# A change to a kernel

A Trainium2 kernel in Tile for eight cores. Each change is traced through the code before it is run; then its result is given, and at the end why.

## The inputs

From the reference program:

~~~python
kernel_name = 'mk_adj_resnorm_d1_adj_r2_e8f7cf'
~~~

The reference program's inputs, by name, type and shape, before any split over the cores:

~~~text
x: bfloat16 [32, 256, 384]
adj: bfloat16 [32, 256, 256]
L0_gnn_wq: bfloat16 [384, 384]
L0_gnn_bq: bfloat16 [384]
L0_gnn_wk: bfloat16 [384, 384]
L0_gnn_bk: bfloat16 [384]
L0_gnn_wv: bfloat16 [384, 384]
L0_gnn_bv: bfloat16 [384]
L0_gnn_wo: bfloat16 [384, 384]
L0_gnn_bo: bfloat16 [384]
L0_gnn_w1: bfloat16 [384, 1536]
L0_gnn_b1: bfloat16 [1536]
L0_gnn_w2: bfloat16 [1536, 384]
L0_gnn_b2: bfloat16 [384]
L0_gnn_alpha1: bfloat16 [384]
L0_gnn_gamma1: bfloat16 [384]
L0_gnn_alpha2: bfloat16 [384]
L0_gnn_gamma2: bfloat16 [384]
~~~

## The kernel

This version passes the check below.

~~~python
import concourse.bass as bass
from concourse import mybir
from concourse.libnrt import PhysicalAddress, get_fabric, logical_to_physical_core_id
BF = mybir.dt.bfloat16
F32 = mybir.dt.float32
ACT = mybir.ActivationFunctionType
ALU = mybir.AluOpType
NB, T, D, H, DH, F = 4, 256, 384, 8, 48, 1536
TOK = NB * T
SCALE = DH ** -0.5
def input_shard_spec():
    c = ("core_a", "core_b", "hbm")
    return {"x": (c, None, None), "adj": (c, None, None)}
def kernel(tc, ins, outs):
    nc = tc.nc
    out = outs[0]
    g = {k[7:]: v for k, v in ins.items() if k.startswith("L0_gnn_")}
    x, adj = ins["x"], ins["adj"]
    xf = x[:, :, :].rearrange("b t d -> (b t) d")
    with (
        tc.sbuf_pool(name="const", bufs=1) as cp,
        tc.sbuf_pool(name="work", bufs=2) as wp,
        tc.psum_pool(name="psA", bufs=2) as psA,
        tc.psum_pool(name="psB", bufs=2) as psB,
        tc.psum_pool(name="psT", bufs=2) as psT,
    ):
        xt = cp.tile([128, 8, D], BF, name="xt")
        wqk = wp.tile([128, 2, 3, D], BF, name="wqk", tag="pT")
        wq, wk = wqk[:, 0], wqk[:, 1]
        wv = cp.tile([128, 3, D], BF, name="wv")
        wo = cp.tile([128, 3, D], BF, name="wo")
        w1 = cp.tile([128, 3, F], BF, name="w1")
        w2 = cp.tile([128, 12, D], BF, name="w2")
        ad = wp.tile([128, NB, 2, T], BF, name="ad", tag="pT")
        R = cp.tile([8, 128], BF, name="R")
        R2 = cp.tile([18, 128], BF, name="R2")
        warm = cp.tile([128, 512], BF, name="warm")
        eps = cp.tile([128, 2], F32, name="eps")
        ident = cp.tile([128, 128], BF, name="ident")
        ones = cp.tile([128, 128], BF, name="ones")
        wqp = cp.tile([128, 3, H, 64], BF, name="wqp")
        wkp = cp.tile([128, 3, H, 64], BF, name="wkp")
        va = cp.tile([128, 8, H, 50], BF, name="va")
        mhalf = cp.tile([128, 2], F32, name="mhalf")
        kw = {k: g[k][:, :].rearrange("(c p) f -> p c f", p=128) for k in ("wq", "wk", "wv", "wo", "w1", "w2")}
        xk = xf.rearrange("(n p) d -> p n d", p=128)
        nc.vector.memset(warm[:], 0.0)
        nc.vector.memset(R[:], 0.0)
        nc.gpsimd.memset(ones[:], 1.0)
        nc.sync.dma_start(out=xt[:, 0:4], in_=xk[:, 0:4])
        nc.scalar.dma_start(out=wq, in_=kw["wq"])
        nc.sync.dma_start(out=wk, in_=kw["wk"])
        nc.gpsimd.affine_select(out=ident[:], in_=ones[:], compare_op=ALU.is_equal, fill=0.0,
                                base=0, pattern=[[-1, 128]], channel_multiplier=1)
        for i, v_ in enumerate(("bq", "bk")):
            nc.scalar.dma_start(out=R[4 * i:4 * i + 4, :].rearrange("q (j e) -> q j e", j=2)[:, :, 0:DH],
                                in_=g[v_][:].rearrange("(q j d) -> q j d", q=4, j=2))
        for (v_, a, n) in (("bv", 8, 3), ("gamma1", 11, 3), ("b1", 14, 12)):
            nc.gpsimd.dma_start(out=R2[a - 8:a - 8 + n, :], in_=g[v_][:].rearrange("(n p) -> n p", p=128))
        nc.sync.dma_start(out=wv[:], in_=kw["wv"])
        nc.sync.dma_start(out=ad[:, 0:2], in_=adj[0:2, :, :].rearrange("b (n p) k -> p b n k", p=128))
        nc.sync.dma_start(out=xt[:, 4:8], in_=xk[:, 4:8])
        nc.sync.dma_start(out=ad[:, 2:4], in_=adj[2:4, :, :].rearrange("b (n p) k -> p b n k", p=128))
        nc.sync.dma_start(out=wo[:], in_=kw["wo"])
        rows = {}
        def load_row(v_):
            t_ = cp.tile([128, D], BF, name="r_" + v_)
            nc.sync.dma_start(out=t_[:], in_=g[v_][:].unsqueeze(0).broadcast_to([128, D]))
            rows[v_] = t_
        for v_ in ("bo", "alpha1", "gamma1", "b2"):
            load_row(v_)
        nc.sync.dma_start(out=w1[:], in_=kw["w1"])
        for v_ in ("alpha2", "gamma2"):
            load_row(v_)
        nc.sync.dma_start(out=w2[:], in_=kw["w2"])
        nc.vector.memset(wqp[:, :, :, DH:64], 0.0)
        nc.vector.memset(wkp[:, :, :, DH:64], 0.0)
        nc.vector.memset(va[:, :, :, DH:DH + 1], 1.0)
        nc.vector.memset(mhalf[:], -0.5)
        nc.vector.memset(eps[:, 0:1], 1e-6)
        nc.vector.memset(eps[:, 1:2], 1e-5)
        nc.vector.tensor_copy(wqp[:, :, :, 0:DH], wq.rearrange("p c (h e) -> p c h e", h=H))
        nc.vector.tensor_copy(wkp[:, :, :, 0:DH], wk.rearrange("p c (h e) -> p c h e", h=H))
        cols = cp.tile([128, 8], F32, name="cols")
        cols2 = cp.tile([128, 18], F32, name="cols2")
        bqs = cp.tile([128, 4], F32, name="bqs")
        bvb = cp.tile([128, 3, 128], BF, name="bvb")
        def warm_up(k):
            pw = psA.tile([128, 2, 512], F32, name="s")
            for i in range(k):
                nc.tensor.matmul(pw[:, i % 2, :], warm[:, 0:128], warm[:], start=True, stop=True)
        def columns1():
            ptr = psT.tile([128, 8], BF, name="tp")
            nc.tensor.transpose(ptr[:], R[:], ident[0:8, 0:8])
            nc.vector.tensor_copy(cols[:], ptr[:])
            nc.vector.tensor_scalar(bqs[:], cols[:, 0:4], SCALE, None, ALU.mult)
        def columns2():
            ptr = psT.tile([128, 18], BF, name="tp")
            nc.tensor.transpose(ptr[:], R2[:], ident[0:18, 0:18])
            nc.vector.tensor_copy(cols2[:], ptr[:])
            nc.vector.tensor_copy(bvb[:], ptr[:, 0:3].unsqueeze(2).broadcast_to([128, 3, 128]))
        qT = wp.tile([128, 4, TOK], BF, name="qT", tag="hT")
        kT = wp.tile([128, 4, TOK], BF, name="kT", tag="hT")
        ea = [cp.tile([128, 2, T], BF, name=f"ea{b}") for b in range(NB)]
        sums = cp.tile([128, 8, H], F32, name="sums")
        xT = [cp.tile([128, 3, 512], BF, name=f"xT{i}") for i in range(2)]
        x1T = [cp.tile([128, 3, 512], BF, name=f"x1T{i}") for i in range(2)]
        x1b = [cp.tile([128, D], BF, name=f"x1b{i}") for i in range(8)]
        xb = [cp.tile([128, D], BF, name=f"xb{i}") for i in range(8)]
        xg = [cp.tile([128, D], BF, name=f"xg{i}") for i in range(8)]
        every = cp.tile([128, 56, D], BF, name="every")
        mine = cp.tile([128, 8, D], BF, name="mine")
        rbo = cp.tile([128, D], BF, name="rbo")
        g1b = cp.tile([128, D], BF, name="g1b")
        def rstd(ssq, n, scale, eps):
            v_ = wp.tile([128, n], F32, name="rv")
            nc.gpsimd.tensor_scalar(v_[:], ssq, scale, eps, ALU.mult, ALU.add)
            r_ = wp.tile([128, n], F32, name="rr")
            nc.gpsimd.tensor_tensor(r_[:], v_[:], mhalf[:, 0:n], ALU.pow)
            return r_
        def rstd_act(ssq, scale, which):
            v_ = wp.tile([128, 1], F32, name="rv")
            nc.scalar.activation(v_[:], ssq, ACT.Sqrt, bias=eps[:, which:which + 1], scale=scale)
            r_ = wp.tile([128, 1], F32, name="rr")
            nc.vector.reciprocal(r_[:], v_[:])
            return r_
        def x_transpose(n):
            pt = psT.tile([128, 3, 128], BF, name="tp")
            for c in range(3):
                nc.tensor.transpose(pt[:, c, :], xt[:, n, c * 128:(c + 1) * 128], ident[:])
            dst = xT[n // 4][:, :, (n % 4) * 128:(n % 4 + 1) * 128]
            if n % 2:
                nc.scalar.copy(dst, pt[:])
            else:
                nc.vector.tensor_copy(dst, pt[:])
        def adj_transpose(b):
            pa = psT.tile([128, 2, 2, 128], BF, name="tp")
            for kt in range(2):
                for qt in range(2):
                    nc.tensor.transpose(pa[:, kt, qt, :], ad[:, b, qt, kt * 128:(kt + 1) * 128], ident[:])
            nc.scalar.activation(ea[b][:], pa[:].rearrange("p k n t -> p k (n t)"), ACT.Exp)
        def qk(hf, pr, evacuate=True):
            ps = psA.tile([128, 2, 512], F32, name="s")
            for i, w_ in enumerate((wqp, wkp)):
                for c in range(3):
                    nc.tensor.matmul(ps[:, i, :], w_[:, c, 2 * pr:2 * pr + 2, :].rearrange("p h e -> p (h e)"),
                                     xT[hf][:, c, :], start=(c == 0), stop=(c == 2))
            if evacuate:
                qk_evacuate(hf, pr, ps)
            return ps
        def qk_evacuate(hf, pr, ps):
            ts = slice(hf * 512, (hf + 1) * 512)
            nc.scalar.activation(qT[:, pr, ts], ps[:, 0, :], ACT.Identity, bias=bqs[:, pr:pr + 1], scale=SCALE)
            nc.vector.tensor_scalar(kT[:, pr, ts], ps[:, 1, :], cols[:, 4 + pr:5 + pr], None, ALU.add)
        def vproj(n):
            ps = psB.tile([128, D], F32, name="mm")
            for c in range(3):
                nc.tensor.matmul(ps[:], xT[n // 4][:, c, (n % 4) * 128:(n % 4 + 1) * 128], wv[:, c, :],
                                 start=(c == 0), stop=(c == 2))
            nc.vector.tensor_copy(va[:, n, :, 0:DH], ps[:].rearrange("p (h e) -> p h e", h=H))
        pTs = {}
        def scores(b, pr):
            if pr == 0:
                pTs[b] = wp.tile([128, H, 2, T], BF, name="pT", tag="pT")
            ps = psA.tile([128, 2, 512], F32, name="s")
            for kt in range(2):
                for j in range(2):
                    nc.tensor.matmul(ps[:, j, kt * 256:(kt + 1) * 256],
                                     kT[64 * j:64 * j + 64, pr, b * T + kt * 128: b * T + kt * 128 + 128],
                                     qT[64 * j:64 * j + 64, pr, b * T:(b + 1) * T], start=True, stop=True)
            e_ = wp.tile([128, 2, 512], BF, name="e_")
            nc.scalar.activation(e_[:], ps[:], ACT.Exp)
            nc.vector.tensor_tensor(pTs[b][:, 2 * pr:2 * pr + 2].rearrange("p j k t -> p j (k t)"), e_[:],
                                    ea[b][:].rearrange("p k t -> p (k t)").unsqueeze(1).broadcast_to([128, 2, 512]),
                                    ALU.mult)
        ctxs, xns = {}, {}
        def pv(n):
            b, qt = n // 2, n % 2
            pc = psB.tile([128, H, 49], F32, name="mm")
            for h in range(H):
                for kt in range(2):
                    nc.tensor.matmul(pc[:, h, :], pTs[b][:, h, kt, qt * 128:(qt + 1) * 128],
                                     va[:, 2 * b + kt, h, 0:49], start=(kt == 0), stop=(kt == 1))
            nc.vector.tensor_copy(sums[:, n, :], pc[:, :, 48])
            rs = wp.tile([128, H], F32, name="rs")
            nc.vector.reciprocal(rs[:], sums[:, n, :])
            ctxs[n] = wp.tile([128, H, DH], BF, name="ctx")
            nc.vector.tensor_tensor(ctxs[n][:], pc[:, :, 0:DH], rs[:].unsqueeze(2).broadcast_to([128, H, DH]), ALU.mult)
        def ctx_transpose(n):
            pt = psT.tile([128, 3, 128], BF, name="tp")
            c2 = ctxs[n][:].rearrange("p h e -> p (h e)")
            for c in range(3):
                nc.tensor.transpose(pt[:, c, :], c2[:, c * 128:(c + 1) * 128], ident[:])
            ctxs[n] = wp.tile([128, 3, 128], BF, name="ctxT")
            nc.scalar.copy(ctxs[n][:], pt[:])
        def wo_norm(n):
            po = psB.tile([128, D], F32, name="mm")
            for c in range(3):
                nc.tensor.matmul(po[:], ctxs[n][:, c, :], wo[:, c, :], start=(c == 0), stop=(c == 2))
            y = wp.tile([128, D], F32, name="y")
            nc.vector.tensor_tensor(y[:], po[:], xb[n][:], ALU.add)
            sq = wp.tile([128, D], BF, name="sq")
            ssq = wp.tile([128, 1], F32, name="ssq")
            nc.scalar.activation(sq[:], y[:], ACT.Square, accum_out=ssq[:])
            r_ = rstd(ssq[:], 1, 1.0 / D, 1e-6)
            xns[n] = wp.tile([128, D], BF, name="xn")
            nc.vector.scalar_tensor_tensor(xns[n][:], y[:], r_[:], rows["alpha1"][:], ALU.mult, ALU.mult)
            nc.gpsimd.tensor_tensor(x1b[n][:], xns[n][:], g1b[:], ALU.add)
        def x1_transpose(n):
            pt = psT.tile([128, 3, 128], BF, name="tp")
            for c in range(3):
                nc.tensor.transpose(pt[:, c, :], xns[n][:, c * 128:(c + 1) * 128], ident[:])
            nc.vector.tensor_tensor(x1T[n // 4][:, :, (n % 4) * 128:(n % 4 + 1) * 128], pt[:],
                                    cols2[:, 3:6].unsqueeze(2).broadcast_to([128, 3, 128]), ALU.add)
        hTs = {}
        def ff1(hf, m2):
            if m2 == 0:
                hTs[hf] = wp.tile([128, 12, 512], BF, name="hT", tag="hT")
            ps = psA.tile([128, 2, 512], F32, name="s")
            for j in range(2):
                m = 2 * m2 + j
                for c in range(3):
                    nc.tensor.matmul(ps[:, j, :], w1[:, c, m * 128:(m + 1) * 128], x1T[hf][:, c, :],
                                     start=(c == 0), stop=(c == 2))
                nc.scalar.activation(hTs[hf][:, m, :], ps[:, j, :], ACT.Silu, bias=cols2[:, 6 + m:7 + m])
        def residual_g(n):
            nc.gpsimd.tensor_tensor(xg[n][:], xt[:, n], rows["gamma2"][:], ALU.add)
        def ff2(n):
            hf, i = n // 4, n % 4
            pz = psB.tile([128, D], F32, name="mm")
            for m in range(12):
                nc.tensor.matmul(pz[:], hTs[hf][:, m, i * 128:(i + 1) * 128], w2[:, m, :], start=(m == 0), stop=(m == 11))
            y2 = wp.tile([128, D], F32, name="y2")
            nc.vector.tensor_tensor(y2[:], pz[:], x1b[n][:], ALU.add)
            sq = wp.tile([128, D], BF, name="sq")
            ssq = wp.tile([128, 1], F32, name="ssq")
            nc.scalar.activation(sq[:], y2[:], ACT.Square, accum_out=ssq[:])
            r_ = rstd_act(ssq[:], 1.0 / D, 0) if hf else rstd(ssq[:], 1, 1.0 / D, 1e-6)
            v1 = wp.tile([128, D], F32, name="v1")
            nc.vector.tensor_tensor(v1[:], y2[:], rows["alpha2"][:], ALU.mult)
            v = wp.tile([128, D], F32, name="v")
            nc.vector.scalar_tensor_tensor(v[:], v1[:], r_[:], xg[n][:], ALU.mult, ALU.add)
            st = wp.tile([128, 6], F32, name="st")
            nc.vector.bn_stats(st[:], v[:])
            mv = wp.tile([128, 2], F32, name="mv")
            nc.vector.bn_aggr(mv[:], st[:])
            r2 = rstd_act(mv[:, 1:2], 1.0, 1) if hf else rstd(mv[:, 1:2], 1, 1.0, 1e-5)
            nc.vector.tensor_scalar(mine[:, n, :], v[:], mv[:, 0:1], r2[:], ALU.subtract, ALU.mult)
        def row_const():
            pr_ = psB.tile([128, D], F32, name="mm")
            for c in range(3):
                nc.tensor.matmul(pr_[:], bvb[:, c, :], wo[:, c, :], start=(c == 0), stop=(c == 2))
            nc.vector.tensor_tensor(rbo[:], pr_[:], rows["bo"][:], ALU.add)
            nc.gpsimd.tensor_tensor(g1b[:], rows["gamma1"][:], rows["b2"][:], ALU.add)
        def residual_b(n):
            nc.gpsimd.tensor_tensor(xb[n][:], xt[:, n], rbo[:], ALU.add)
        steps = """
        WU12 XT0 XT1 XT2 XT3 QC AT0 QK01 S00 QK02 S01 AT1 QK03 S02 VP0 S03 VP1 S10 VP2 S11 VP3 S12 AT2 AT3 S13
        RC RB0 RB1 XT4 XT5 PV0 XT6 PV1 XT7 QK10 CT0 CT1 RB2 RB3 QK11 WO0 S20 WO1 QK12 PV2 S21 PV3 XN0 QK13 XN1
        RB4 RB5 S22 CT2 CT3 VP4 S23 WO2 VP5 WO3 S30 VP6 VP7 S31 RB6 RB7 XN2 S32 XN3 PV4 S33 PV5
        FA00 CT4 CT5 FA01 WO4 WO5 PV6 FA02 PV7 RG0 RG1 XN4 FA03 XN5 CT6 CT7 FA04 WO6 FA05 WO7 RG2 RG3 FB0 XN6 FB1
        XN7 RG4 RG5 FB2 FB3 RG6 RG7 FA10 FA11 FA12 FA13 FA14 FA15 FB4 FB5 FB6 FB7
        """.split()
        def qk_first():
            ps = qk(0, 0, False)
            columns1()
            columns2()
            qk_evacuate(0, 0, ps)
        call = dict(QC=qk_first, WU=warm_up, XT=x_transpose, AT=adj_transpose, QK=qk, S=scores, VP=vproj, PV=pv, CT=ctx_transpose, WO=wo_norm,
                    XN=x1_transpose, FA=ff1, FB=ff2, RC=row_const, RB=residual_b, RG=residual_g)
        def run(names):
            for st_ in names:
                k = st_.rstrip("0123456789")
                arg = st_[len(k):]
                call[k](*([int(arg)] if k == "WU" else (int(c) for c in arg)))
        ov = out[:, :, :].rearrange("(r b) (t p) d -> r p (b t) d", b=NB, p=128)
        fabric = get_fabric()
        pieces = ((0, 4), (4, 6), (6, 7), (7, 8))
        def exchange(cc, which):
            for arm in tc.SwitchCoreId([mybir.EngineType.Pool, mybir.EngineType.SP]):
                rank = arm.logical % 8
                first = arm.logical - rank
                def address(r):
                    return PhysicalAddress.from_phys(logical_to_physical_core_id(first + r, arm.node_id_4),
                                                     node_id=arm.node_id_4)
                def mask(r):
                    me, to = address(r), address(0)
                    return fabric.reachable_engines(me.rid, int(me.se_id), to.rid, int(to.se_id))
                for gi in which:
                    lo, hi = pieces[gi]
                    w = hi - lo
                    if rank:
                        to = address(0)
                        cc.remote_dma(every[:, lo * 7 + (rank - 1) * w: lo * 7 + rank * w, :], mine[:, lo:hi, :],
                                      remote_sem=cc.sems[gi], pid=to.pnc, routing_id=to.rid, dma_engine_mask=mask(rank))
                    else:
                        nc.sync.dma_start(out=ov[0, :, lo:hi], in_=mine[:, lo:hi, :])
                        if gi == 0:
                            cc.wait_entry_barrier(synchronizes=[every[:]])
                        cc.wait_inc(cc.sems[gi], sum(bin(mask(r)).count("1") for r in range(1, 8)), acquire=[every[:]])
                        got = every[:, lo * 7:hi * 7].rearrange("p (r t) d -> p r t d", t=w)
                        for t in range(w):
                            nc.sync.dma_start(out=ov[1:8, :, lo + t].rearrange("r p d -> p r d"), in_=got[:, :, t])
        cut = steps.index("FA12")
        with tc.collective(replica_groups=[list(range(8))], shared_outs=[every[:]], sems=len(pieces)) as cc:
            with tc.manual_schedule(engines={mybir.EngineType.PE}):
                run(steps[:cut])
            exchange(cc, [0])
            with tc.manual_schedule(engines={mybir.EngineType.PE}):
                run(steps[cut:])
            exchange(cc, [1, 2, 3])
~~~

## The check

Each version is built for the chip and then run in the instruction-level simulator with its race detector on. The run must end, and the outputs must be finite and agree with the reference within bounds. A version can fail by a data race, a semaphore race, a deadlock, NaN or inf, wrong values, a read of memory that it has not written, or a refusal by the build. The simulator fills memory that was never written with NaN and refuses most reads of bytes that still belong to an earlier tile. Tile gives a tile its slot at its first write; tiles of one tag take their slots in the order in which the code first writes them, while other ready work may be reordered; a deadlock over slots is found when the kernel is built. The race detector takes semaphore waits and drains, with what follows from them, as order. Queue order serves between TensorE's matmuls and transposes, except in the row-tile case below; on another engine it does not order a compute instruction's write after an earlier compute instruction's read, whatever the distance. It also counts as data races, when nothing orders them, two engines on one PSUM bank and 32-partition quadrant, reads included; two matmuls from different row tiles of one tiling mode into one bank and quadrant; and two Pool instructions in which different Q7 cores both read or both write the same 16 partitions, the cores being counted from each operand's start partition. A wait on an engine's compute instruction covers its earlier compute instructions. Most reads of SBUF or PSUM bytes last written under another tensor's name are refused, padding included.

## Change 1, to the kernel above

~~~diff
--- before.py
+++ after.py
@@ -99,8 +99,8 @@
             nc.tensor.transpose(ptr[:], R2[:], ident[0:18, 0:18])
             nc.vector.tensor_copy(cols2[:], ptr[:])
             nc.vector.tensor_copy(bvb[:], ptr[:, 0:3].unsqueeze(2).broadcast_to([128, 3, 128]))
-        qT = wp.tile([128, 4, TOK], BF, name="qT", tag="hT")
-        kT = wp.tile([128, 4, TOK], BF, name="kT", tag="hT")
+        qT = [cp.tile([128, 4, 512], BF, name=f"qT{i}") for i in range(2)]
+        kT = [cp.tile([128, 4, 512], BF, name=f"kT{i}") for i in range(2)]
         ea = [cp.tile([128, 2, T], BF, name=f"ea{b}") for b in range(NB)]
         sums = cp.tile([128, 8, H], F32, name="sums")
         xT = [cp.tile([128, 3, 512], BF, name=f"xT{i}") for i in range(2)]
@@ -149,9 +149,8 @@
                 qk_evacuate(hf, pr, ps)
             return ps
         def qk_evacuate(hf, pr, ps):
-            ts = slice(hf * 512, (hf + 1) * 512)
-            nc.scalar.activation(qT[:, pr, ts], ps[:, 0, :], ACT.Identity, bias=bqs[:, pr:pr + 1], scale=SCALE)
-            nc.vector.tensor_scalar(kT[:, pr, ts], ps[:, 1, :], cols[:, 4 + pr:5 + pr], None, ALU.add)
+            nc.scalar.activation(qT[hf][:, pr], ps[:, 0, :], ACT.Identity, bias=bqs[:, pr:pr + 1], scale=SCALE)
+            nc.vector.tensor_scalar(kT[hf][:, pr], ps[:, 1, :], cols[:, 4 + pr:5 + pr], None, ALU.add)
         def vproj(n):
             ps = psB.tile([128, D], F32, name="mm")
             for c in range(3):
@@ -160,14 +159,15 @@
             nc.vector.tensor_copy(va[:, n, :, 0:DH], ps[:].rearrange("p (h e) -> p h e", h=H))
         pTs = {}
         def scores(b, pr):
+            o = b % 2 * T
             if pr == 0:
                 pTs[b] = wp.tile([128, H, 2, T], BF, name="pT", tag="pT")
             ps = psA.tile([128, 2, 512], F32, name="s")
             for kt in range(2):
                 for j in range(2):
                     nc.tensor.matmul(ps[:, j, kt * 256:(kt + 1) * 256],
-                                     kT[64 * j:64 * j + 64, pr, b * T + kt * 128: b * T + kt * 128 + 128],
-                                     qT[64 * j:64 * j + 64, pr, b * T:(b + 1) * T], start=True, stop=True)
+                                     kT[b // 2][64 * j:64 * j + 64, pr, o + kt * 128:o + kt * 128 + 128],
+                                     qT[b // 2][64 * j:64 * j + 64, pr, o:o + T], start=True, stop=True)
             e_ = wp.tile([128, 2, 512], BF, name="e_")
             nc.scalar.activation(e_[:], ps[:], ACT.Exp)
             nc.vector.tensor_tensor(pTs[b][:, 2 * pr:2 * pr + 2].rearrange("p j k t -> p j (k t)"), e_[:],
@@ -197,7 +197,7 @@
             po = psB.tile([128, D], F32, name="mm")
             for c in range(3):
                 nc.tensor.matmul(po[:], ctxs[n][:, c, :], wo[:, c, :], start=(c == 0), stop=(c == 2))
-            y = wp.tile([128, D], F32, name="y")
+            y = wp.tile([128, D], BF, name="y")
             nc.vector.tensor_tensor(y[:], po[:], xb[n][:], ALU.add)
             sq = wp.tile([128, D], BF, name="sq")
             ssq = wp.tile([128, 1], F32, name="ssq")
@@ -213,38 +213,42 @@
             nc.vector.tensor_tensor(x1T[n // 4][:, :, (n % 4) * 128:(n % 4 + 1) * 128], pt[:],
                                     cols2[:, 3:6].unsqueeze(2).broadcast_to([128, 3, 128]), ALU.add)
         hTs = {}
-        def ff1(hf, m2):
-            if m2 == 0:
-                hTs[hf] = wp.tile([128, 12, 512], BF, name="hT", tag="hT")
-            ps = psA.tile([128, 2, 512], F32, name="s")
-            for j in range(2):
-                m = 2 * m2 + j
+        def ff1(gr, part):
+            w = 256 if gr else 512
+            k = 1024 // w
+            if part == 0:
+                hTs[gr] = wp.tile([128, 12, w], BF, name="hT", tag="hT")
+            src = x1T[1][:, :, (gr - 1) * 256:gr * 256] if gr else x1T[0][:]
+            ps = psA.tile([128, k, w], F32, name="s")
+            for j in range(k):
+                m = k * part + j
                 for c in range(3):
-                    nc.tensor.matmul(ps[:, j, :], w1[:, c, m * 128:(m + 1) * 128], x1T[hf][:, c, :],
+                    nc.tensor.matmul(ps[:, j, :], w1[:, c, m * 128:(m + 1) * 128], src[:, c],
                                      start=(c == 0), stop=(c == 2))
-                nc.scalar.activation(hTs[hf][:, m, :], ps[:, j, :], ACT.Silu, bias=cols2[:, 6 + m:7 + m])
+                nc.scalar.activation(hTs[gr][:, m, :], ps[:, j, :], ACT.Silu, bias=cols2[:, 6 + m:7 + m])
         def residual_g(n):
             nc.gpsimd.tensor_tensor(xg[n][:], xt[:, n], rows["gamma2"][:], ALU.add)
         def ff2(n):
-            hf, i = n // 4, n % 4
+            residual_g(n)
+            gr, i = (n // 2 - 1, n % 2) if n > 3 else (0, n)
             pz = psB.tile([128, D], F32, name="mm")
             for m in range(12):
-                nc.tensor.matmul(pz[:], hTs[hf][:, m, i * 128:(i + 1) * 128], w2[:, m, :], start=(m == 0), stop=(m == 11))
-            y2 = wp.tile([128, D], F32, name="y2")
+                nc.tensor.matmul(pz[:], hTs[gr][:, m, i * 128:(i + 1) * 128], w2[:, m, :], start=(m == 0), stop=(m == 11))
+            y2 = wp.tile([128, D], BF, name="y2")
             nc.vector.tensor_tensor(y2[:], pz[:], x1b[n][:], ALU.add)
             sq = wp.tile([128, D], BF, name="sq")
             ssq = wp.tile([128, 1], F32, name="ssq")
             nc.scalar.activation(sq[:], y2[:], ACT.Square, accum_out=ssq[:])
-            r_ = rstd_act(ssq[:], 1.0 / D, 0) if hf else rstd(ssq[:], 1, 1.0 / D, 1e-6)
-            v1 = wp.tile([128, D], F32, name="v1")
+            r_ = rstd_act(ssq[:], 1.0 / D, 0) if n > 5 else rstd(ssq[:], 1, 1.0 / D, 1e-6)
+            v1 = wp.tile([128, D], BF, name="v1")
             nc.vector.tensor_tensor(v1[:], y2[:], rows["alpha2"][:], ALU.mult)
-            v = wp.tile([128, D], F32, name="v")
+            v = wp.tile([128, D], BF, name="v")
             nc.vector.scalar_tensor_tensor(v[:], v1[:], r_[:], xg[n][:], ALU.mult, ALU.add)
             st = wp.tile([128, 6], F32, name="st")
             nc.vector.bn_stats(st[:], v[:])
             mv = wp.tile([128, 2], F32, name="mv")
             nc.vector.bn_aggr(mv[:], st[:])
-            r2 = rstd_act(mv[:, 1:2], 1.0, 1) if hf else rstd(mv[:, 1:2], 1, 1.0, 1e-5)
+            r2 = rstd_act(mv[:, 1:2], 1.0, 1) if n > 5 else rstd(mv[:, 1:2], 1, 1.0, 1e-5)
             nc.vector.tensor_scalar(mine[:, n, :], v[:], mv[:, 0:1], r2[:], ALU.subtract, ALU.mult)
         def row_const():
             pr_ = psB.tile([128, D], F32, name="mm")
@@ -256,10 +260,10 @@
             nc.gpsimd.tensor_tensor(xb[n][:], xt[:, n], rbo[:], ALU.add)
         steps = """
         WU12 XT0 XT1 XT2 XT3 QC AT0 QK01 S00 QK02 S01 AT1 QK03 S02 VP0 S03 VP1 S10 VP2 S11 VP3 S12 AT2 AT3 S13
-        RC RB0 RB1 XT4 XT5 PV0 XT6 PV1 XT7 QK10 CT0 CT1 RB2 RB3 QK11 WO0 S20 WO1 QK12 PV2 S21 PV3 XN0 QK13 XN1
-        RB4 RB5 S22 CT2 CT3 VP4 S23 WO2 VP5 WO3 S30 VP6 VP7 S31 RB6 RB7 XN2 S32 XN3 PV4 S33 PV5
-        FA00 CT4 CT5 FA01 WO4 WO5 PV6 FA02 PV7 RG0 RG1 XN4 FA03 XN5 CT6 CT7 FA04 WO6 FA05 WO7 RG2 RG3 FB0 XN6 FB1
-        XN7 RG4 RG5 FB2 FB3 RG6 RG7 FA10 FA11 FA12 FA13 FA14 FA15 FB4 FB5 FB6 FB7
+        RC RB0 RB1 XT4 XT5 PV0 XT6 PV1 XT7 QK10 CT0 CT1 RB2 RB3 QK11 WO0 WO1 PV2 QK12 PV3 XN0 QK13 XN1 CT2 CT3 VP4 WO2
+        VP5 WO3 VP6 VP7 XN2 XN3 FA00 FA01 FA02 FA03 FA04 FA05 RB4 RB5
+        S20 S21 FB0 S22 S23 S30 FB1 PV4 S31 PV5 S32 CT4 FB2 CT5 S33 WO4 PV6 WO5 PV7 FB3 CT6 CT7 RB6 RB7 XN4 XN5 WO6 WO7
+        FA10 FA11 XN6 FA12 XN7 FB4 FB5 FA20 FA21 FA22 FB6 FB7
         """.split()
         def qk_first():
             ps = qk(0, 0, False)
@@ -275,7 +279,7 @@
                 call[k](*([int(arg)] if k == "WU" else (int(c) for c in arg)))
         ov = out[:, :, :].rearrange("(r b) (t p) d -> r p (b t) d", b=NB, p=128)
         fabric = get_fabric()
-        pieces = ((0, 4), (4, 6), (6, 7), (7, 8))
+        pieces = ((0, 2), (2, 4), (4, 5), (5, 6), (6, 7), (7, 8))
         def exchange(cc, which):
             for arm in tc.SwitchCoreId([mybir.EngineType.Pool, mybir.EngineType.SP]):
                 rank = arm.logical % 8
@@ -301,11 +305,9 @@
                         got = every[:, lo * 7:hi * 7].rearrange("p (r t) d -> p r t d", t=w)
                         for t in range(w):
                             nc.sync.dma_start(out=ov[1:8, :, lo + t].rearrange("r p d -> p r d"), in_=got[:, :, t])
-        cut = steps.index("FA12")
+        cut1 = steps.index("XN4")
         with tc.collective(replica_groups=[list(range(8))], shared_outs=[every[:]], sems=len(pieces)) as cc:
-            with tc.manual_schedule(engines={mybir.EngineType.PE}):
-                run(steps[:cut])
-            exchange(cc, [0])
-            with tc.manual_schedule(engines={mybir.EngineType.PE}):
-                run(steps[cut:])
-            exchange(cc, [1, 2, 3])
+            run(steps[:cut1])
+            exchange(cc, [0, 1])
+            run(steps[cut1:])
+            exchange(cc, [2, 3, 4, 5])
~~~

### Trace

1. The diff, in order.
- `qT`, `kT` leave tag `hT` and become two `[128, 4, 512]` BF tiles each, in `cp`.
- `qk_evacuate` indexes `qT[hf][:, pr]` and `kT[hf][:, pr]`.
- `scores` reads half `b // 2` at offset `o = b % 2 * T`.
- `y`, `y2`, `v1`, `v` go from F32 to BF.
- `ff1` takes group `gr` (512, 256 and 256 tokens), with `ps` as `[128, k, w]`.
- `ff2` calls `residual_g(n)`, picks group and index, and uses `rstd_act` only for n > 5.
- The step order changes and the RG steps go.
- `pieces` grows from 4 to 6, with 6 semaphores.
- Both PE `manual_schedule` blocks go; the cut is at `XN4`, with `exchange(cc, [0, 1])` there and `[2, 3, 4, 5]` at the end.

2. Space, in bytes per partition. `cp` without q and k: `xt` 6144, `wv` and `wo` 4608, `w1` and `w2` 18432, `R`, `R2`, `ident`, `ones` 1024, `warm` 1024, `wqp` and `wkp` 6144, `va` 6400, six rows 4608, `bvb` 768, `ea` 4096, `sums` 256, `xT` and `x1T` 12288, `x1b`, `xb`, `xg` 18432, `every` 43008, `mine` 6144, `rbo` and `g1b` 1536. That makes 134912, plus 224 for the small tiles padded to 32: 135136. The four new tiles add 4 × 4096 = 16384, giving 151520. `wp`: `pT` 16384, `hT` 24576, `e_` 4096, eight BF tags of 1536 (ctx, ctxT, y, sq, xn, y2, v1, v) 12288, six small tags 384: 57728. Total 209248. The Trainium skill's SBUF page leaves about 208 KiB after the descriptor scratch. About 3,600 bytes remain, so the kernel fits; the F32 to BF narrowing saved 6144.

3. q and k indices. Batch 0: half 0, o = 0. Batch 1: half 0, o = 256. Batch 3: half 1, o = 256, and kt = 1 reads 384:512. `qk(hf, pr)` writes 512 columns of that half for two heads. S20 to S33 follow QK10 to QK13. Every read byte is written under its own name.

4. Does a slot wait form a cycle? `hT`: `hTs[0]`, `hTs[1]`, then `hTs[2]` in the first slot. FA20 comes after FB0 to FB3, the readers of `hTs[0]`. `pT`: `wqk`, `ad`, `pTs[0]` to `pTs[3]`. S20 needs PV0 and PV1, S30 needs PV2 and PV3, and all stand earlier. One place is inverted: S10 writes `pTs[1]` into the slot of `ad`, while AT2 and AT3 still read `ad` later in the list. S10's and S11's products then hold both `e_` slots and S12's Exp waits. AT2 and AT3 use `psT` and write `ea`, needing neither `e_` nor `pT`, so ready transposes and their Exp may go ahead. Then `ad` is released and S10 proceeds. Without a manual PE order that freedom only grows.

5. Remaining rotating tags. `ctx`: PV6 needs CT4 and PV7 needs CT5; the list has `CT4 FB2 CT5 S33 WO4 PV6 WO5 PV7`. `ctxT`: CT6 and CT7 follow WO4 and WO5. `xn`: WO2 follows XN0, WO3 follows XN1, WO4 and WO5 follow XN2 and XN3, and WO6 and WO7 follow XN4 and XN5. No owner waits on a later step.

6. `ff1` groups. gr = 0: w = 512, k = 2, parts 0 to 5 give m 0 to 11. gr = 1: w = 256, k = 4, parts 0 to 2 give m 0 to 3, 4 to 7, 8 to 11. `src` for gr = 2 is columns 256:512 of `x1T[1]`, tokens 6 and 7. FA10 follows XN4 and XN5; FA20 follows XN6 and XN7. `ff2`: n = 4 gives (1, 0), n = 5 gives (1, 1), n = 7 gives (2, 1). All 12 blocks of each `hT` are written.

7. PSUM sharing is new here. `[128, 4, 256]` F32 is 4 KiB, so j = 0 and j = 1 share a bank. Can PE write j = 1 while Silu reads j = 0? Tile tracks dependencies per bank within a tensor and serializes the two engines, so the j = 1 matmuls wait for Silu. The `start` of j = 1 clears bits but not data (the Trainium skill's PSUM page), and group j = 0 is already complete. Banks in all remain 4 + 2 + 2 = 8.

8. PE reordering without `manual_schedule`. In `pv` eight groups share one bank, and a later head's `start` between kt = 0 and kt = 1 would spoil a sum. The bank tracker keeps queue order between TensorE instructions on one bank, so the program order in the tile holds. In `scores`, row tiles j = 0 and j = 1 land in different banks, and reuse of a slot waits for Exp over the whole tile. No row-tile conflict follows.

9. Narrowed operands. `y` and `y2` are BF written to SBUF from PSUM; the 4-byte write rule for VectorE concerns PSUM destinations. `ssq`, `st`, `mv`, `r_` stay F32, so accumulators are not narrowed. The VectorE computes in fp32 inside, so `bn_stats` on BF input yields F32 statistics. Each rounding is about 2^-9 relative, in a path already rounding `xb`, `xn` and `mine` to BF.

10. Pool and residuals. `residual_g(n)` now stands directly before use; `gamma2` and `xt` are loaded, and `xg[n]` has one tile per n, so no write follows a read. RB4 and RB5 precede WO4 and WO5; RB6 and RB7 precede WO6 and WO7.

11. Exchange. Pieces cover 0:2, 2:4, 4:5, 5:6, 6:7, 7:8; `every` ranges are 0:14, 14:28, 28:35, 35:42, 42:49, 49:56, disjoint and totalling 56. Each piece has its own semaphore and each wait sums masks of seven senders once. The entry barrier remains at `gi == 0`, in the first call. FB0 to FB3 stand before `XN4`, so pieces 0 and 1 are written.

12. Can rank 0's Pool, blocked there, hang later `rstd` and `residual_g` for n = 4 to 7? Its wait needs only the other ranks' pieces 0 and 1, which need their own FB0 to FB3 and the entry signal, already given. The senders need nothing from rank 0's later steps. This delays Pool work without closing a cycle.

13. Weighing. Nothing certain was found. The riskiest new access is the shared bank in `ff1`, closed by the bank-level ordering of the `ps[:, j, :]` matmuls after the preceding `nc.scalar.activation(hTs[gr][:, m, :], ps[:, j, :], ...)`. Lesser risks are the margin of about 3,600 bytes and the freed PE schedule around `ad`. The forecast is a pass.

Verdict before the run: it passes the check (chance of passing: 77 in 100).

### Result

The version passed the check.

## Why change 1 passed

A near version deadlocked:

~~~text
concourse.bass_interp.DeadlockException: Deadlock detected!
Tile hT_680 (needed by I-685, InstActivation from kernel.py::228) is waiting for a slot of tag 'hT' (without tag= or offset=, a tile's tag is its name) of pool 'work' (bufs=2); all of that tag's slots are held by kT_170, qT_169.
Tile s_699 (needed by I-700, InstMatmult from kernel.py::226) is waiting for a slot of tag 's' (without tag= or offset=, a tile's tag is its name) of pool 'psA' (bufs=2); all of that tag's slots are held by s_681, s_690.
If the tiles on a line above must be live at the same time, raise bufs= for their tag or give some of them another tag.
[cut]
~~~

From that version to this one:

~~~diff
--- before.py
+++ after.py
@@ -100,6 +100,6 @@
             nc.vector.tensor_copy(cols2[:], ptr[:])
             nc.vector.tensor_copy(bvb[:], ptr[:, 0:3].unsqueeze(2).broadcast_to([128, 3, 128]))
-        qT = wp.tile([128, 4, TOK], BF, name="qT", tag="hT")
-        kT = wp.tile([128, 4, TOK], BF, name="kT", tag="hT")
+        qT = [cp.tile([128, 4, 512], BF, name=f"qT{i}") for i in range(2)]
+        kT = [cp.tile([128, 4, 512], BF, name=f"kT{i}") for i in range(2)]
         ea = [cp.tile([128, 2, T], BF, name=f"ea{b}") for b in range(NB)]
         sums = cp.tile([128, 8, H], F32, name="sums")
@@ -150,7 +150,6 @@
             return ps
         def qk_evacuate(hf, pr, ps):
-            ts = slice(hf * 512, (hf + 1) * 512)
-            nc.scalar.activation(qT[:, pr, ts], ps[:, 0, :], ACT.Identity, bias=bqs[:, pr:pr + 1], scale=SCALE)
-            nc.vector.tensor_scalar(kT[:, pr, ts], ps[:, 1, :], cols[:, 4 + pr:5 + pr], None, ALU.add)
+            nc.scalar.activation(qT[hf][:, pr], ps[:, 0, :], ACT.Identity, bias=bqs[:, pr:pr + 1], scale=SCALE)
+            nc.vector.tensor_scalar(kT[hf][:, pr], ps[:, 1, :], cols[:, 4 + pr:5 + pr], None, ALU.add)
         def vproj(n):
             ps = psB.tile([128, D], F32, name="mm")
@@ -161,4 +160,5 @@
         pTs = {}
         def scores(b, pr):
+            o = b % 2 * T
             if pr == 0:
                 pTs[b] = wp.tile([128, H, 2, T], BF, name="pT", tag="pT")
@@ -167,6 +167,6 @@
                 for j in range(2):
                     nc.tensor.matmul(ps[:, j, kt * 256:(kt + 1) * 256],
-                                     kT[64 * j:64 * j + 64, pr, b * T + kt * 128: b * T + kt * 128 + 128],
-                                     qT[64 * j:64 * j + 64, pr, b * T:(b + 1) * T], start=True, stop=True)
+                                     kT[b // 2][64 * j:64 * j + 64, pr, o + kt * 128:o + kt * 128 + 128],
+                                     qT[b // 2][64 * j:64 * j + 64, pr, o:o + T], start=True, stop=True)
             e_ = wp.tile([128, 2, 512], BF, name="e_")
             nc.scalar.activation(e_[:], ps[:], ACT.Exp)
~~~

The risky place is the new order: `FA00 FA01 FA02 FA03 FA04 FA05` now stands before `S20` to `S33`. `ff1` with part 0 opens `hTs[0]` under tag `hT`, and the later `scores` of batches 2 and 3 still read q and k. What keeps this right is `qT = [cp.tile([128, 4, 512], BF, name=f"qT{i}") for i in range(2)]` and its `kT` twin: q and k no longer occupy the two `hT` slots, so the first Silu can write at once.

The near version kept both under `tag="hT"`. Its message says `hT_680`, needed by an activation, waits while `kT_170, qT_169` hold all slots. They are freed only after `S33`. The Silus therefore never drain `s_681` and `s_690`, likely `FA00` and `FA01`, and `s_699`, likely `FA02`, has no PSUM slot. `S20` needs an `s` tile too and comes after those, so the reads that would free q and k cannot run.

The deciding rule: tiles of one tag get slots at first write, in code order, as the check's text says, and a slot is freed only after its tile's last access, read or write. The kernel before the change shared `hT` safely because `FA00` followed `S33`. The near version produced no program, so nothing reached a chip.

The trace in hindsight. The forecast was right. Step 4 decided it by listing `hT` as `hTs[0]`, `hTs[1]`, `hTs[2]` only, after step 1 noted that q and k leave the tag. It never said what their stay would cause, and step 5 left out tag `s`; step 13 named the shared bank in `ff1` instead.

Step 12 is false in "rank 0's Pool, blocked there" and "This delays Pool work": `cc.wait_inc` without `block_collective=True` executes nothing and holds no engine; later accesses to `every` wait.

The byte total 209248 and the `every` ranges recount correctly. The pass settles the doubts about space, the `ad` slot and the free PE order for the build and simulator.

To carry over. When steps are reordered so that a tile's first write moves ahead of another tile's last reads, check whether both share a pool tag, and whether a second rotating tag, here `s`, stops those reads from going first.
